# A change to a kernel

A Trainium2 kernel in raw Bass. Each change is traced through the code before it is run; then its result is given, and at the end why.

## The kernel

This version passes the check below. Parts that the changes do not touch are left out, as marked.

~~~python
from contextlib import ExitStack
from dataclasses import dataclass, field
import concourse.bass as bass
from concourse import mybir
F32 = mybir.dt.float32
BF16 = mybir.dt.bfloat16
I32 = mybir.dt.int32
ALU = mybir.AluOpType
ACT = mybir.ActivationFunctionType
AX_X = mybir.AxisListType.X
DVE = mybir.EngineType.DVE
ACTIVATION = mybir.EngineType.Activation
P = 128
CHUNKS = 4
GROUP = CHUNKS * P
WINDOW = 64
# ... lines 17 to 37 left out
SETS = 3
CODE_SETS = 5
EDGE_SLOTS = 4
SUPERS, CAP = 8, 28
# ... lines 42 to 48 stand in the diff
@dataclass
class Pass:
# ... lines 51 to 65 left out
def gnn_kernel(nc, x, src, dst, edge_attr, edge_weight, W1, b1, W2, b2,
               mlp_w1, mlp_b1, mlp_w2, mlp_b2, lin1_w, lin2_w, lin2_b, lin_w, lin_b, out):
    N, F = x.shape
# ... lines 69 to 72 left out
    NC = NG * CHUNKS
# ... lines 74 to 76 left out
    NB = -(-N // P)
# ... lines 78 to 86 left out
    PT = SUPERS * CAP
    PG = PT // CHUNKS
# ... lines 89 to 119 left out
        for i, part in enumerate(spread(TILE_CHUNKS, slots)):
            plan.onehots[start + i] = [(number * TILE_CHUNKS + q, BUILT[number], q) for q in part]
    def place_product(plan, order, start, slots):
        for i, part in enumerate(spread(NB, slots)):
# ... lines 124 to 152 left out
        before = None
# ... lines 154 to 206 left out
    def last_packed(j):
        done = [h for h in range(PG + 1) if h == PG
                or packed_edge(CHUNKS * h) * N / E - SLACK >= (j + 1) * P]
        return min(done)
    PACKED_UPDATES, PACKED_TAIL = {}, []
    at = -1
    for j in range(NB):
        at = max(at + 1, last_packed(j))
        if at < PG:
# ... lines 216 to 221 stand in the diff
        def psum(name, shape):
            return ctx.enter_context(nc.psum_tensor(name, shape, F32))
        def sem(name):
            return ctx.enter_context(nc.semaphore(name))
# ... lines 226 to 231 stand in the diff
        z_nodes = sb("z_nodes", [P, NB, F], stack=early_x)
        W1_sb = sb("W1_sb", [P, H], stack=early_x)
        W2_sb = sb("W2_sb", [P, HM, F], stack=early_x)
        W1_T = sb("W1_T", [P, HM, P], stack=early_x)
        b1_cols = sb("b1_cols", [P, HM, P], stack=early_x)
        early_x.close()
        late_x = ExitStack()
        attr_T = sb("attr_T", [R, 3, GROUP], stack=late_x)
        hidden_T = sb("hidden_T", [P, 2, CHUNKS, P], stack=late_x)
        mlp_w1_sb = sb("mlp_w1_sb", [R, P], stack=late_x)
        mlp_w2_sb = sb("mlp_w2_sb", [P, F], stack=late_x)
        mlp_b1_col = sb("mlp_b1_col", [P, 1], stack=late_x)
        mlp_b2_all = sb("mlp_b2_all", [3, F], stack=late_x)
        b2_split = sb("b2_split", [3, 2, F], BF16, stack=late_x)
        b2_pick = sb("b2_pick", [3, F], stack=late_x)
        b2_parts = sb("b2_parts", [3, F], BF16, stack=late_x)
        b2_ones = sb("b2_ones", [3, P], BF16, stack=late_x)
        lin2_sb = sb("lin2_sb", [P, F], stack=late_x)
# ... lines 250 to 257 stand in the diff
        packed_T = sb("packed_T", [RF, 2, WIDE])
        early = ExitStack()
# ... lines 260 to 305 left out
        inv_count = sb("inv_count", [P, NB])
# ... lines 307 to 315 left out
        z_T = sb("z_T", [P, SETS, P])
        z_row = sb("z_row", [P, SETS, P])
        h2_T = sb("h2_T", [P, SETS, P])
        row_out = sb("row_out", [P, SETS, F])
        x_in = sb("x_in", [P, SETS, F])
        stats2 = sb("stats2", [P, SETS, 6])
        mv2 = sb("mv2", [P, SETS, 2])
        std2 = sb("std2", [P, SETS])
        rstd2 = sb("rstd2", [P, SETS])
        ident = sb("ident", [P, P])
        triangle = sb("triangle", [P, P], BF16)
        ones_b = sb("ones_b", [P, 2], BF16)
        ones = sb("ones", [P, P])
# ... lines 329 to 331 left out
        W12 = sb("W12", [P, F])
        b12_all = sb("b12_all", [P, F])
# ... lines 334 to 339 stand in the diff
        part_i = src_idx[:].rearrange("p g k -> p (g k)")
        iota_lo_i = ring[:].rearrange("p s k f -> p (s k f)").bitcast(I32).rearrange(
# ... lines 342 to 346 left out
        iota_i = z_row[:].rearrange("p s f -> p (s f)")[:, 0:CHUNKS * WINDOW].bitcast(I32)
        step_up, step_over = h2_T[:, 0, :], h2_T[:, 1, :]
        active = table_in[:].rearrange("p s b f -> p (s b f)").bitcast(BF16)[:, 0:NC]
        junk = x_in[:].rearrange("p s f -> p (s f)").bitcast(BF16)
# ... lines 351 to 353 left out
        low_row = row_out[0:1].rearrange("p s f -> p (s f)")[:, 0:NG]
        low_row_i = low_row.bitcast(I32)
        ps_banks = psum("ps_banks", [P, 5, 512])
        ps_count, ps_window = ps_banks[:, 0:4, :], ps_banks[:, 4, 0:WINDOW]
        ps_agg = ps_banks[:, 3:5, :]
        ps_product = psum("ps_product", [P, 512])
        ps_node = psum("ps_node", [P, 512])
        ps_pack = psum("ps_pack", [P, 512])
# ... lines 362 to 404 left out
        table_ready = sem("table_ready")
# ... lines 406 to 411 stand in the diff
        W12_done = sem("W12_done")
        W12_ready = sem("W12_ready")
# ... lines 414 to 441 left out
        flushed = [None] + [sem(f"flushed_{c}") for c in (1, 2, 3)]
# ... lines 443 to 454 left out
        z_ready = [None] + [sem(f"z_ready_{c}") for c in (1, 2, 3)]
        row_ready = [None] + [sem(f"row_ready_{c}") for c in (1, 2, 3)]
        table_stored = sem("table_stored")
        row_stored = [sem(f"row_stored_{b}") for b in range(SETS)]
        x_block = [sem(f"x_block_{b}") for b in range(SETS)]
        mid_stored = [sem(f"mid_stored_{b}") for b in range(SETS)]
# ... lines 461 to 470 left out
        z_row_ready = sem("z_row_ready")
# ... lines 472 to 480 stand in the diff
        v_added = sem("v_added")
        def wait(eng, semaphore, count):
            if not (isinstance(count, int) and count <= 0):
                eng.wait_ge(semaphore, count)
        def hold(eng):
            eng.sem_inc(held, 1)
        def in_set(b):
            return len(range(b, NB, SETS))
        def wait_stored(eng, c):
            for b in range(SETS):
                eng.wait_ge(row_stored[b], 16 * in_set(b) * (c - 1))
        def wait_row_free(eng, c, j):
            b = j % SETS
            wait(eng, row_stored[b], 16 * (in_set(b) * (c - 1) + j // SETS))
# ... lines 495 to 502 left out
        def node_bank(i):
            return ps_count[:, i, :]
        def start_bank(q):
# ... lines 506 to 511 stand in the diff
            eng.wait_ge(flag_ready, 1)
# ... lines 513 to 523 left out
        def _(sp):
# ... lines 525 to 536 left out
                sp.dma_start(to[HALF - 1:HALF, 1, 0:TAIL], row(of[E - TAIL:E])).then_inc(loaded, 16)
            for i in range(PARTS):
# ... lines 539 to 544 stand in the diff
                               (mlp_b2_all[:], mlp_b2.partition_broadcast(3))):
                    sp.dma_start(to, of).then_inc(late_loaded, 16)
                for to, of in ((mlp_b1_col[:], mlp_b1), (lin2_b_col[:], lin2_b)):
                    sp.dma_start(to, column(of), allow_slow_non_contiguous=True).then_inc(late_loaded, 16)
            def store_row(c, j):
                sp.wait_ge(row_ready[c], j + 1)
                n = LAST_ROWS if c == 3 and j == NB - 1 else P
                to = (None, table[2], table[3], out)[c]
                sp.dma_start(to[j * P:j * P + n, :], row_out[0:n, j % SETS, :]
                             ).then_inc(row_stored[j % SETS], 16)
            def load_x(c, j):
                b = j % SETS
                if c == 2:
                    wait(sp, mid_stored[b], 16 * (j // SETS))
                    n = LAST_ROWS if j == NB - 1 else P
                    sp.dma_start(x_in[0:n, b, :], x[j * P:j * P + n, :]).then_inc(x_block[b], 16)
                else:
# ... lines 562 to 567 stand in the diff
            def load_attr(q):
                s = q % EDGE_SLOTS
# ... lines 570 to 603 left out
            def load_attr_T(h):
                s = h % 3
# ... lines 606 to 612 stand in the diff
                    if c == 2:
                        sp.wait_ge(block_used[1], NB * len(KEPT))
                        for b in range(2):
# ... lines 616 to 621 stand in the diff
                            load_table(b)
                    for n in range(SLOT_COUNT[c]):
# ... lines 624 to 635 left out
                        if c == 1 and n - 1 in plan.updates:
                            store_row(1, plan.updates[n - 1])
# ... lines 638 to 651 left out
                    if c == 1:
                        left = [plan.updates[SLOT_COUNT[1] - 1]] if SLOT_COUNT[1] - 1 in plan.updates else []
                        for j in left + plan.tail:
                            store_row(1, j)
                    else:
                        first = NB - len(plan.tail)
                        for j in range(first - 1, NB):
                            if j >= first and j + 1 < NB:
                                load_x(2, j + 1)
                            store_mid(j)
                            store_row(2, j)
                load_x(3, 0)
                for h in range(PG):
                    if h + 2 < PG:
                        load_attr_T(h + 2)
                    if h in PACKED_UPDATES:
                        j = PACKED_UPDATES[h]
                        if j + 1 < NB:
                            load_x(3, j + 1)
# ... lines 671 to 683 stand in the diff
                    store_row(1, j)
                for j in range(NB):
                    load_x(2, j)
                    store_mid(j)
                    store_row(2, j)
# ... lines 689 to 712 left out
            def link(ins):
                chain[0] += 1
                ins.then_inc(pool_chain, 1)
                pool.wait_ge(pool_chain, chain[0])
# ... lines 717 to 822 left out
        def _(act):
# ... lines 824 to 846 left out
            nc.scalar.copy(iota_lo[:], iota_lo_i).then_inc(hist_iota, 1)
            act.wait_ge(weight_T_ready, 2)
            halves(ps_count, angle).then_inc(weight_copied, 1)
# ... lines 850 to 858 left out
            for b in range(NB):
                last = nc.scalar.activation(scratch[:, b, :], nodes[:, b, :], ACT.Square,
                                            bias=minus_mean[:, b:b + 1], accum_out=var[:, b:b + 1])
            last.then_inc(act_chain, 1)
            act.wait_ge(act_chain, 2)
            nc.scalar.activation(std[:], var[:], ACT.Sqrt, bias=eps_col[:, 0:1], scale=1.0 / F
# ... lines 865 to 871 left out
            for q in range(-(-NB // 4)):
                act.wait_ge(table_turned, q + 1)
                n = min(4, NB - 4 * q) * P
                nc.scalar.copy(acc[:, 4 * q * P:4 * q * P + n], start_bank(q)[:, 0:n]
                               ).then_inc(start_ready, 1)
            act.wait_ge(angle_ready, 1)
            nc.scalar.activation(angle[:], angle[:], ACT.Sin, bias=half_pi[:, 0:1],
                                 scale=-6.283185307179586).then_inc(sin_ready, 1)
            act.wait_ge(params_loaded, PARAMS)
            act.wait_ge(W1_turned, 1)
# ... lines 882 to 888 stand in the diff
                    act.wait_ge(block_used[2], NB * (PLAN[2].tiles.index(BUILT[number - 1]) + 1))
# ... lines 890 to 892 left out
                nc.scalar.copy(adjacency[:, b, :, CLEAR:COLS],
                               zeros[:, 0:COLS - CLEAR].unsqueeze(1).to_broadcast([P, 2 * HIGH, COLS - CLEAR])
                               ).then_inc(cleared, 1)
            def chunk_columns(chunks):
                if not chunks:
                    return []
                tile, first = chunks[0][1:]
                at = tile * TILE_CHUNKS + first
                _, columns = nc.values_load_multi_w_load_instructions(
                    chunk_at[0:1, at:at + len(chunks)], engines=[ACTIVATION], min_val=0, max_val=COLS - SPAN,
                    skip_runtime_bounds_check_because="the fast path has been tested for it")
                return columns
# ... lines 905 to 920 left out
            def split_high(c, b):
# ... lines 922 to 924 left out
                nc.scalar.copy(parts[0], source).then_inc(high_ready, 1)
            def split_middle(c, b):
                source, parts = half_blocks(c, b)
                act.wait_ge(rest_ready, SPLITS * (c - 1) + b + 1)
                nc.scalar.copy(parts[1], source).then_inc(middle_ready, 1)
# ... lines 930 to 940 left out
            def pack_out(q):
# ... lines 942 to 948 left out
                for k in range(CHUNKS):
                    wait(act, packed_out, q * CHUNKS + k)
                    nc.scalar.copy(packed_T[:, run % 2, bass.ds(at[k], WINDOW)],
                                   ps_pack[0:RF, k * WINDOW:(k + 1) * WINDOW]).then_inc(packed_out, 1)
            def node_2(j, part, bank):
                b = j % SETS
                if part == 0:
                    act.wait_ge(var2_ready, j + 1)
                    nc.scalar.activation(std2[:, b:b + 1], mv2[:, b, 1:2], ACT.Sqrt, bias=eps_col[:, 0:1]
# ... lines 958 to 961 left out
                if part == 2:
# ... lines 963 to 976 stand in the diff
                nc.scalar.activation(hidden_T[:, slot, :, :], bank.rearrange("p (k e) -> p k e", k=CHUNKS),
                                     ACT.Silu, bias=mlp_b1_col[:, 0:1]).then_inc(hidden_ready, 1)
            def fast_path():
                act.wait_ge(early_done, 1)
# ... lines 981 to 1030 left out
                if last in PLAN[2].updates:
                    for part in range(3):
                        node_2(PLAN[2].updates[last], part, ps_node)
# ... lines 1034 to 1037 left out
                silu(0, 0, hidden_bank(0))
                for h in range(PG):
# ... lines 1040 to 1053 stand in the diff
                    for part in range(3):
                        node_2(j, part, ps_node)
                act.wait_ge(late_loaded, LATE)
                def body(i):
                    for s in range(SLOTS):
                        g = SLOTS * i + s
                        wait(act, edge_turned, g + 1)
                        nc.scalar.copy(attr_T[:, s % 2, :], ps_product[0:R, :]).then_inc(edge_T_ready, 1)
# ... lines 1062 to 1069 stand in the diff
            vec = nc.vector
            chain = [0]
            def link(ins):
                chain[0] += 1
                ins.then_inc(dve_chain, 1)
                dve.wait_ge(dve_chain, chain[0])
# ... lines 1076 to 1080 left out
            vec.memset(ones[:], 1.0)
# ... lines 1082 to 1117 left out
            vec.tensor_tensor_scan(sum_row[:, 1:NC + 1], ones[0:1, 0:1].to_broadcast([1, NC]), total_row, 0.0,
                                   ALU.mult, ALU.add).then_inc(sums_ready, 1)
# ... lines 1120 to 1138 left out
            vec.tensor_scalar(degree[:], inv_count[:], 1.0, None, ALU.add).then_inc(degree_ready, 1)
            dve.wait_ge(root_ready, 1)
            link(vec.reciprocal(dinv[:], dinv[:]))
            dve.wait_ge(std_ready, 1)
            link(vec.reciprocal(row_scale[:], std[:]))
            link(vec.tensor_tensor(row_scale[:], row_scale[:], dinv[:], ALU.mult))
            dve.wait_ge(z_nodes_ready, 1)
            for i in range(PARTS):
                zi = z_nodes[:, i * BP:(i + 1) * BP, :]
                vec.scalar_tensor_tensor(
                    out=zi, in0=zi, scalar=0.0,
                    in1=row_scale[:, i * BP:(i + 1) * BP].unsqueeze(2).to_broadcast([P, BP, F]),
                    op0=ALU.max, op1=ALU.mult).then_inc(table_ready, 1)
            dve.wait_ge(disorder_summed, 1)
            link(vec.tensor_reduce(wrong[:], ps_pack[0:1, NB:NB + 2], AX_X, ALU.add))
            link(vec.tensor_scalar(wrong[:], wrong[:], 0.0, None, ALU.is_equal))
            dve.wait_ge(slack_ready, 1)
            link(vec.tensor_reduce(excess[:], slack[:], AX_X, ALU.max))
            link(vec.scalar_tensor_tensor(out=fast[:], in0=excess[:], scalar=0.0, in1=wrong[:],
# ... lines 1158 to 1164 stand in the diff
            def tiled(v):
                return v.rearrange("p (t c) -> p t c", c=TILE_CHUNKS)
# ... lines 1167 to 1172 left out
            link(vec.tensor_scalar(code_f, code_T[:], float(SPAN), float(CODE_ONE), ALU.mult, ALU.add))
            dve.wait_ge(chunk_bases_spread, 1)
            link(vec.tensor_tensor(tiled(column), of_tiles(fields[:, 0, 0:NC]), tiled(ps_node[:, 0:NT]), ALU.subtract))
            inner = tiled(column)[:, :, 0:TILE_CHUNKS - 1]
            link(vec.tensor_tensor(shared, of_tiles(fields[:, 0, 0:NC])[:, :, 0:TILE_CHUNKS - 1],
                                   ps_product[:, 0:NT - TILES].rearrange("p (t c) -> p t c", t=TILES), ALU.is_equal))
            link(vec.scalar_tensor_tensor(out=shared, in0=inner, scalar=float(1 - SPAN), in1=shared,
                                          op0=ALU.add, op1=ALU.mult))
            link(vec.tensor_tensor(inner, inner, shared, ALU.subtract))
            link(vec.tensor_tensor(code_f, code_f, column, ALU.add))
            link(vec.tensor_copy(code_T[:], code_f))
            link(vec.tensor_scalar(code_T[:], code_T[:], 16, None, ALU.logical_shift_left))
            first = of_tiles(fields[0:1, 0, 0:NC])
            vec.tensor_tensor(tiled(chunk_at[:]), first, first[:, :, 0:1].to_broadcast([1, TILES, TILE_CHUNKS]),
                              ALU.subtract)
            vec.tensor_copy(tile_at[:].unsqueeze(2), first[:, :, 0:1]).then_inc(codes_ready, 1)
# ... lines 1189 to 1198 left out
            vec.scalar_tensor_tensor(out=angle[:], in0=angle[:], scalar=-1.0, in1=angle[:],
                                     op0=ALU.mult, op1=ALU.max).then_inc(angle_ready, 1)
# ... lines 1201 to 1208 left out
            dve.wait_ge(W12_ready, 1)
            dve.wait_ge(start_ready, -(-NB // 4))
            dve.sem_inc(early_done, 1)
# ... lines 1212 to 1264 left out
            def read_packed(run):
# ... lines 1266 to 1268 left out
                vec.tensor_copy(packed_base[:], ps_pack[:, 128:128 + CAP]).then_inc(packed_bases, 1)
# ... lines 1270 to 1275 left out
            def columns(j):
                return acc[:, j * P:(j + 1) * P]
            def node_1(j, part, bank):
                b = j % SETS
                if part == 0:
                    wait_acc()
                    vec.tensor_scalar(z_T[:, b, :], columns(j), 1.0, None, ALU.mult).then_inc(z_ready[1], 1)
                if part == 1:
                    dve.wait_ge(y_done, j + 1)
                    vec.scalar_tensor_tensor(out=z_row[:, b, :], in0=bank[:, 0:F], scalar=dinv[:, j:j + 1],
                                             in1=b12_all[:], op0=ALU.mult, op1=ALU.add).then_inc(z_scaled, 1)
                    wait_row_free(dve, 1, j)
                    dve.wait_ge(z_scaled, j + 1)
                    vec.tensor_scalar(row_out[:, b, :], z_row[:, b, :], dinv[:, j:j + 1], None, ALU.mult
                                      ).then_inc(row_ready[1], 1)
# ... lines 1291 to 1293 left out
            def node_2(j, part, bank):
                b = j % SETS
                zb, xb = z_row[:, b, :], x_in[:, b, :]
                if part == 0:
                    wait_acc()
                    vec.tensor_scalar(z_T[:, b, :], columns(j), 1.0, None, ALU.mult).then_inc(z_ready[2], 1)
                    dve.wait_ge(z_ready[2], j + 1)
                    acc_done(vec.tensor_scalar(columns(j), zeros[:], 1.0, None, ALU.mult), acc_reset[2], j + 1)
                if part == 1:
                    dve.wait_ge(turned, j + 1)
                    wait(dve, z_turned, j - SETS + 1)
                    vec.scalar_tensor_tensor(out=zb, in0=bank[:, 0:F], scalar=dinv[:, j:j + 1], in1=b2_all[:],
                                             op0=ALU.mult, op1=ALU.add).then_inc(z_summed, 1)
                    dve.wait_ge(z_summed, 2 * j + 1)
                    dve.wait_ge(x_block[b], 16 * (j // SETS + 1))
                    vec.tensor_tensor(xb, xb, zb, ALU.add).then_inc(z_summed, 1)
# ... lines 1310 to 1313 left out
                if part == 2:
                    dve.wait_ge(std2_ready, j + 1)
                    vec.reciprocal(rstd2[:, b:b + 1], std2[:, b:b + 1]).then_inc(rstd2_ready, 1)
# ... lines 1317 to 1338 stand in the diff
                dve.wait_ge(late_loaded, LATE)
                high, middle = b2_split[:, 0, :], b2_split[:, 1, :]
# ... lines 1341 to 1345 left out
                link(vec.tensor_scalar(b2_pick[:], high, ident[0:3, 0:1], None, ALU.mult))
                link(vec.scalar_tensor_tensor(out=b2_pick[:], in0=middle, scalar=ident[0:3, 1:2], in1=b2_pick[:],
                                              op0=ALU.mult, op1=ALU.add))
                vec.scalar_tensor_tensor(out=b2_parts[:], in0=mlp_b2_all[:], scalar=ident[0:3, 2:3], in1=b2_pick[:],
                                         op0=ALU.mult, op1=ALU.add).then_inc(bias_ready, 1)
            def fast_path():
# ... lines 1352 to 1409 left out
                def packed_message(h):
# ... lines 1411 to 1413 left out
                    for k in range(CHUNKS):
                        last = vec.scalar_tensor_tensor(
                            out=ring[:, s, k, :], in0=ps_filter[:, h % 2, k * P:(k + 1) * P],
                            scalar=packed_cut[:, CHUNKS * h + k:CHUNKS * h + k + 1], in1=ring[:, s, k, :],
                            op0=ALU.mult, op1=ALU.mult)
                    last.then_inc(message_ready, 1)
                def packed_flush(h):
                    _, at = nc.values_load_multi_w_load_instructions(
                        packed_base_i[0:1, CHUNKS * h:CHUNKS * (h + 1)], engines=[DVE], min_val=0, max_val=N - 1,
                        skip_runtime_bounds_check_because="a packed tile's first dst is a node")
                    dve.wait_ge(summed[3], h + 1)
                    for k in range(CHUNKS):
                        wait_acc()
                        to = acc[:, bass.ds(at[k], WINDOW)]
                        acc_done(vec.tensor_tensor(to, to, ps_agg[:, h % 2, k * WINDOW:(k + 1) * WINDOW], ALU.add),
                                 flushed[3], CHUNKS * h + k + 1)
                dve.wait_ge(late_loaded, LATE)
# ... lines 1431 to 1450 stand in the diff
                chain[0] = links_before
# ... lines 1452 to 1456 left out
                def message(i, s):
# ... lines 1458 to 1460 left out
                    for k in range(CHUNKS):
                        last = vec.scalar_tensor_tensor(
                            out=ring[:, s, k, :], in0=ps_filter[:, s % 2, k * P:(k + 1) * P],
                            scalar=fields[:, 2, bass.ds(g * CHUNKS + k, 1)],
                            in1=ring[:, s, k, :], op0=ALU.mult, op1=ALU.mult)
                    last.then_inc(message_ready, 1)
                def general_windows(c, g, s):
                    wait(dve, window_moved, g * (NW + 1) + (c - 1) * NG * (NW + 1))
                    vec.tensor_copy(iota_w[:], iota_f[:]).then_inc(window_moved, 1)
                    with dve.Fori(0, NW) as w:
# ... lines 1471 to 1478 left out
                        vec.tensor_tensor(to, to, ps_agg[:, s % 2, 0:WINDOW], ALU.add).then_inc(flushed[c], 1)
                        vec.tensor_scalar(iota_w[:], iota_w[:], float(WINDOW), None, ALU.add
                                          ).then_inc(window_moved, 1)
                for c in (1, 2, 3):
# ... lines 1483 to 1491 left out
                                stage_indices(c, g + SLOTS, s)
# ... lines 1493 to 1500 stand in the diff
                            else:
                                (node_1, node_2)[c - 1](j, part, ps_node)
# ... lines 1503 to 1506 left out
        def _(pe):
            mm, turn = nc.tensor.matmul, nc.tensor.transpose
            def rows_turned(tile, ps, semaphore):
                for t in range(2):
                    for k in range(CHUNKS):
                        last = turn(ps[:, t, k * HALF:(k + 1) * HALF], tile[:, t, k * P:(k + 1) * P],
                                    ident[0:HALF, 0:HALF])
# ... lines 1514 to 1526 left out
            first = fields[0:1, 0, 0:NC]
# ... lines 1528 to 1551 left out
            mm(ps_pack[0:1, NB:NB + 2], ones[:, 0:1], disorder[:], start=True, stop=True).then_inc(disorder_summed, 1)
# ... lines 1553 to 1560 left out
            for b in range(NB):
# ... lines 1562 to 1566 left out
                last = turn(start_bank(q)[:, b % 4 * P:(b % 4 + 1) * P], z_nodes[:, b, :], ident[:])
# ... lines 1568 to 1570 left out
            for lo, hi, ps in ((0, 512, ps_count[:, 0, :]), (512, NC, ps_count[:, 1, 0:NC - 512])):
                last = mm(ps, triangle[:], active[:, lo:hi], start=True, stop=True)
# ... lines 1573 to 1575 left out
            for m in range(HM):
                last = turn(ps_node[:, m * P:(m + 1) * P], W1_sb[:, m * P:(m + 1) * P], ident[:])
            last.then_inc(W1_turned, 1)
            pe.wait_ge(W1_T_ready, 1)
            pe.wait_ge(b1_ready, 1)
            for ps, left in ((ps_product[:, 0:F], W1_T), (ps_product[:, F:2 * F], b1_cols)):
# ... lines 1582 to 1587 stand in the diff
                pe.wait_ge(gathered[s], rows_gathered(c, n))
                wait(pe, flushed[c], n)
                for k in range(CHUNKS):
                    last = mm(ps_window, ring[:, s, k, :], onehot[:, n % 2, k, :],
                              start=(k == 0), stop=(k == CHUNKS - 1))
                last.then_inc(summed[c], 1)
            def count_chunk(m, tile, q):
# ... lines 1595 to 1598 left out
                for half in range(2):
                    last = mm(chunk_banks(m)[:, half, :], left(m),
                              code_onehot[:, m % CODE_SETS, half * HIGH * SPAN:(half + 1) * HIGH * SPAN],
                              start=True, stop=(q == 0))
                for half in range(2) if q else ():
                    shared = code_onehot[:, (m - 1) % CODE_SETS, half * HIGH * SPAN:(half + 1) * HIGH * SPAN]
                    last = mm(chunk_banks(m)[:, half, :].rearrange("p (b n) -> p b n", n=SPAN)[:, :, 0], left(m - 1),
# ... lines 1606 to 1640 left out
            def node_1(j, part, bank):
                b = j % SETS
                if part == 0:
                    pe.wait_ge(z_ready[1], j + 1)
                    if bank is ps_node:
                        wait(pe, acc_reset[1], j)
                    mm(bank[:, 0:F], z_T[:, b, :], W12[:], start=True, stop=True).then_inc(y_done, 1)
                if part == 1:
                    pe.wait_ge(row_ready[1], j + 1)
                    turn(bank[:, P:2 * P], row_out[:, b, :], ident[:]).then_inc(y_T_done, 1)
            def node_2(j, part, bank):
                b = j % SETS
                if part == 0:
                    pe.wait_ge(z_ready[2], j + 1)
                    if bank is ps_node:
                        wait(pe, row_ready[2], j)
                    turn(bank[:, 0:P], z_T[:, b, :], ident[:]).then_inc(turned, 1)
                if part == 1:
                    pe.wait_ge(z_row_ready, j + 1)
                    turn(bank[:, P:2 * P], z_row[:, b, :], ident[:]).then_inc(z_turned, 1)
# ... lines 1661 to 1678 stand in the diff
                   b2_parts[:].unsqueeze(1).to_broadcast([3, CHUNKS, F]), start=True, stop=False)
                wait(pe, hidden_ready, g + 1)
                for k in range(CHUNKS):
                    last = mm(ps_filter[:, slot, k * P:(k + 1) * P], hidden_T[:, slot, k, :],
                              mlp_w2_sb[:], start=False, stop=(k == CHUNKS - 1))
                last.then_inc(filter_ready, 1)
            def fast_path():
                pe.wait_ge(early_done, 1)
                for c in (1, 2):
                    plan = PLAN[c]
                    node = (node_1, node_2)[c - 1]
                    if c == 2:
                        pe.wait_ge(flushed[1], SLOT_COUNT[1])
# ... lines 1692 to 1736 left out
                def hidden(h):
                    pe.wait_ge(attr_T_loaded[h % 3], 16 * (h // 3 + 1))
                    wait(pe, hidden_ready, h - 1)
                    mm(hidden_bank(h), mlp_w1_sb[:], attr_T[:, h % 3, :], start=True, stop=True).then_inc(hidden_done, 1)
                def sum_packed(h):
                    pe.wait_ge(message_ready, h + 1)
                    pe.wait_ge(onehot_ready[3], h + 1)
                    wait(pe, flushed[3], CHUNKS * (h - 1))
                    for k in range(CHUNKS):
                        last = mm(ps_agg[:, h % 2, k * WINDOW:(k + 1) * WINDOW], ring[:, h % SLOTS, k, :],
                                  onehot[:, h % 2, k, :], start=True, stop=True)
                    last.then_inc(summed[3], 1)
                pe.wait_ge(bias_ready, 1)
                pe.wait_ge(tile_added[2], TILES)
                pe.wait_ge(flushed[2], SLOT_COUNT[2])
                pe.wait_ge(packed_read, SUPERS)
                def unused_products(bank, count):
                    for _ in range(count):
                        mm(ps_agg[:, bank, 0:COLS], table_parts[:, 0, 0, :], adjacency[:, 0, 0, :],
                           start=True, stop=True)
                hidden(0)
# ... lines 1758 to 1784 stand in the diff
                for c in (1, 2, 3):
                    if c == 3:
                        pe.wait_ge(bias_ready, 1)
                    def body(i):
                        for s in range(SLOTS):
                            g = SLOTS * i + s
                            if c == 3:
# ... lines 1792 to 1797 left out
                                for k in range(CHUNKS):
                                    last = turn(ps_product[0:R, k * P:(k + 1) * P], edge_in[:, s, k, 0:R], ident[:])
# ... lines 1800 to 1802 left out
                                mm(ps_pack[:], mlp_w1_sb[:], attr_T[:, s % 2, :], start=True, stop=True
# ... lines 1804 to 1809 left out
                            with pe.Fori(0, NW) as w:
                                wait(pe, onehot_ready[c], g * NW + w + 1)
                                for k in range(CHUNKS):
                                    last = mm(ps_agg[:, s % 2, 0:WINDOW], ring[:, s, k, :], onehot[:, s % 2, k, :],
                                              start=(k == 0), stop=(k == CHUNKS - 1))
# ... lines 1815 to 1822 stand in the diff
                            else:
                                (node_1, node_2)[c - 1](j, part, ps_node)
# ... lines 1825 to 1828 left out
def kernel(**inputs):
# ... lines 1830 to 1835 left out
    for name in _INS:
        a = _np.ascontiguousarray(inputs[name])
        arrays[f"in_{name}_dram"] = a
        args.append(nc.dram_tensor(f"in_{name}_dram", a.shape, _mybir.dt.from_np(a.dtype), kind="ExternalInput").ap())
# ... lines 1840 to 1844 left out
~~~

## The check

Each version is built for the chip and then run in the instruction-level simulator with its race detector on. The run must end, and the outputs must be finite and agree with the reference within bounds. A version can fail by a data race, a semaphore race, a deadlock, NaN or inf, wrong values, a read of memory that it has not written, or a refusal by the build. The simulator fills memory that was never written with NaN and refuses most reads of bytes that still belong to an earlier tile. The race detector takes semaphore waits and drains, with what follows from them, as order. Queue order serves between TensorE's matmuls and transposes, except in the row-tile case below; on another engine it does not order a compute instruction's write after an earlier compute instruction's read, whatever the distance. It also counts as data races, when nothing orders them, two engines on one PSUM bank and 32-partition quadrant, reads included; two matmuls from different row tiles of one tiling mode into one bank and quadrant; and two Pool instructions in which different Q7 cores both read or both write the same 16 partitions, the cores being counted from each operand's start partition. A wait on an engine's compute instruction covers its earlier compute instructions. Most reads of SBUF or PSUM bytes last written under another tensor's name are refused, padding included.

## Change 1, to the kernel above

~~~diff
--- before.py
+++ after.py
@@ -42,7 +42,6 @@
 PACK_SLACK = 128
 FIRST_PACK = 9
 WARM_UP = 24
-KEEP_WARM = 6
 CODE_ONE = 0x3F80
 ROUND = 1.5 * 2.0 ** 23
 FIELDS = 3
@@ -216,6 +215,7 @@
             PACKED_UPDATES[at] = j
         else:
             PACKED_TAIL.append(j)
+    assert len(PACKED_TAIL) <= 2
     with ExitStack() as ctx:
         def sb(name, shape, dt=F32, stack=ctx):
             return stack.enter_context(nc.sbuf_tensor(name, shape, dt))
@@ -226,6 +226,7 @@
         table = [None] + [nc.dram_tensor(f"node_table_{c}", [NB * P, F], F32, kind="Internal").ap()
                           for c in (1, 2, 3)]
         x_mid = nc.dram_tensor("x_mid", [NB * P, F], F32, kind="Internal").ap()
+        inv_rows = nc.dram_tensor("inv_rows", [NB, P], F32, kind="Internal").ap()
         kept_tiles = nc.dram_tensor("kept_tiles", [len(KEPT), P, NB * COLS], BF16, kind="Internal").ap()
         packed_attr = nc.dram_tensor("packed_attr", [R, PT * P], F32, kind="Internal").ap()
         early_x = ExitStack()
@@ -250,8 +251,7 @@
         lin2_b_col = sb("lin2_b_col", [P, 1], stack=late_x)
         lin_sb = sb("lin_sb", [P, F], stack=late_x)
         lin_b_all = sb("lin_b_all", [P, F], stack=late_x)
-        scale_diag = sb("scale_diag", [P, P], stack=late_x)
-        scale_all = sb("scale_all", [P, P], stack=late_x)
+        scale_in = sb("scale_in", [P, SETS, P], stack=late_x)
         iota_f = sb("iota_f", [P, CHUNKS, WINDOW], stack=late_x)
         iota_w = sb("iota_w", [P, CHUNKS, WINDOW], stack=late_x)
         late_x.close()
@@ -334,6 +334,7 @@
         b1_col = sb("b1_col", [P, HM])
         b2_all = sb("b2_all", [P, F])
         lin1_sb = sb("lin1_sb", [P, F])
+        inv_out = x_in[0:NB, SETS - 1, :]
         packed_rel, packed_cut = packed_dst[:, 0, :], packed_dst[:, 1, :]
         test_row = packed_dst[0:1].rearrange("p f t -> p (f t)")
         dst_T = pack_at
@@ -406,6 +407,9 @@
         table_turned = sem("table_turned")
         start_ready = sem("start_ready")
         early_done = sem("early_done")
+        inv_ready = sem("inv_ready")
+        inv_turned = sem("inv_turned")
+        inv_stored = sem("inv_stored")
         W1_turned = sem("W1_turned")
         W1_T_ready = sem("W1_T_ready")
         b1_ready = sem("b1_ready")
@@ -472,9 +476,6 @@
         z_turned = sem("z_turned")
         h2_ready = sem("h2_ready")
         xf_done = sem("xf_done")
-        diag_ready = sem("diag_ready")
-        scale_done = sem("scale_done")
-        scale_ready = sem("scale_ready")
         u_done = sem("u_done")
         u_ready = sem("u_ready")
         v_done = sem("v_done")
@@ -506,6 +507,10 @@
             return (ps_agg[:, 0, :], ps_agg[:, 1, :], ps_count[:, 0, :], ps_count[:, 1, :])[q % 4]
         def chunk_banks(m):
             return ps_count[:, m % 2 * 2:m % 2 * 2 + 2, 0:HIGH * SPAN]
+        def u_bank(j):
+            return (ps_pack if j in PACKED_TAIL[1:] else ps_node)[:, 0:P]
+        def v_bank(j):
+            return ps_count[:, 0 if j in PACKED_TAIL[1:] else 2, 0:F]
         def hidden_bank(h):
             return (ps_product[:], ps_pack[:])[h % 2]
         def branch(eng, fast_path, general_path):
@@ -539,6 +544,9 @@
                 sp.wait_ge(table_ready, i + 1)
                 sp.dma_start(table[1][i * BP * P:(i + 1) * BP * P, :].rearrange("(b p) f -> p b f", p=P),
                              z_nodes[:, i * BP:(i + 1) * BP, :]).then_inc(table_stored, 16)
+            def store_inverse():
+                sp.wait_ge(early_done, 1)
+                sp.dma_start(inv_rows, inv_out).then_inc(inv_stored, 16)
             def late_params():
                 for to, of in ((mlp_w1_sb[:], mlp_w1), (mlp_w2_sb[:], mlp_w2), (lin2_sb[:], lin2_w),
                                (lin_sb[:], lin_w), (lin_b_all[:], lin_b.partition_broadcast(P)),
@@ -562,6 +570,7 @@
                     sp.wait_ge(mid_stored[b], 16 * in_set(b))
                     wait(sp, row_ready[3], j - SETS + 1)
                     sp.dma_start(x_in[:, b, :], x_mid[j * P:(j + 1) * P, :]).then_inc(x_block[b], 16)
+                    sp.dma_start(scale_in[:, b, :], inv_rows[j, :].partition_broadcast(P)).then_inc(x_block[b], 16)
             def store_mid(j):
                 sp.wait_ge(z_summed, 2 * (j + 1))
                 sp.dma_start(x_mid[j * P:(j + 1) * P, :], x_in[:, j % SETS, :]).then_inc(mid_stored[j % SETS], 16)
@@ -606,7 +615,7 @@
                 wait(sp, hidden_done, h - 2)
                 sp.dma_start(attr_T[:, s, :], packed_attr[:, h * GROUP:(h + 1) * GROUP]).then_inc(attr_T_loaded[s], 16)
             def fast_path():
-                sp.wait_ge(early_done, 1)
+                store_inverse()
                 for c in (1, 2):
                     plan = PLAN[c]
                     before = -1
@@ -616,6 +625,7 @@
                             sp.wait_ge(tile_kept[b], 16 * PARTS * len([t for t in range(len(KEPT)) if t % 2 == b]))
                         for i in range(PARTS):
                             load_tile(LOADED[0], i)
+                        sp.wait_ge(inv_stored, 16)
                         load_x(2, 0)
                         wait_stored(sp, 2)
                         for b in range(2):
@@ -671,13 +681,13 @@
                         if j:
                             store_row(3, j - 1)
                 first = NB - len(PACKED_TAIL)
-                store_row(3, first - 1)
-                for j in PACKED_TAIL:
-                    if j + 1 < NB:
-                        load_x(3, j + 1)
+                for j in PACKED_TAIL[1:]:
+                    load_x(3, j)
+                for j in range(first - 1, NB):
                     store_row(3, j)
             def general_path():
-                sp.wait_ge(early_done, 1)
+                store_inverse()
+                sp.wait_ge(inv_stored, 16)
                 sp.wait_ge(table_stored, 16 * PARTS)
                 late_params()
                 for j in range(NB):
@@ -882,7 +892,9 @@
             nc.scalar.copy(W1_T[:], ps_node[:, 0:H].rearrange("p (m i) -> p m i", m=HM)).then_inc(W1_T_ready, 1)
             act.wait_ge(W12_done, 1)
             nc.scalar.copy(W12[:], ps_product[:, 0:F])
-            nc.scalar.copy(b12_all[:], ps_product[:, F:2 * F]).then_inc(W12_ready, 1)
+            nc.scalar.copy(b12_all[:], ps_product[:, F:2 * F])
+            act.wait_ge(inv_turned, 1)
+            nc.scalar.copy(inv_out, ps_pack[0:NB, 0:P]).then_inc(W12_ready, 1)
             def clear(number):
                 b = buffer_of(1 if number <= len(KEPT) else 2, BUILT[number])
                 if number > len(KEPT):
@@ -963,14 +975,10 @@
                     act.wait_ge(xf_done, j + 1)
                     wait_row_free(act, 2, j)
                     nc.scalar.copy(row_out[:, b, :], bank[:, 2 * P:2 * P + F]).then_inc(row_ready[2], 1)
-            def node_3(j, part):
-                if part == 0:
-                    act.wait_ge(scale_done, j + 1)
-                    nc.scalar.copy(scale_all[:], ps_count[:, 2, P:2 * P]).then_inc(scale_ready, 1)
-                if part == 1:
-                    act.wait_ge(u_done, j + 1)
-                    nc.scalar.activation(z_row[:, j % SETS, :], ps_node[:, 0:P], ACT.Silu, bias=lin2_b_col[:, 0:1]
-                                         ).then_inc(u_ready, 1)
+            def node_3(j):
+                act.wait_ge(u_done, j + 1)
+                nc.scalar.activation(z_row[:, j % SETS, :], u_bank(j), ACT.Silu, bias=lin2_b_col[:, 0:1]
+                                     ).then_inc(u_ready, 1)
             def silu(g, slot, bank):
                 wait(act, filter_ready, g - 1)
                 wait(act, hidden_done, g + 1)
@@ -1040,14 +1048,11 @@
                     if h + 1 < PG:
                         silu(h + 1, (h + 1) % 2, hidden_bank(h + 1))
                     if h - 1 in PACKED_UPDATES:
-                        node_3(PACKED_UPDATES[h - 1], 1)
-                    if h in PACKED_UPDATES:
-                        node_3(PACKED_UPDATES[h], 0)
+                        node_3(PACKED_UPDATES[h - 1])
                 if PG - 1 in PACKED_UPDATES:
-                    node_3(PACKED_UPDATES[PG - 1], 1)
+                    node_3(PACKED_UPDATES[PG - 1])
                 for j in PACKED_TAIL:
-                    node_3(j, 0)
-                    node_3(j, 1)
+                    node_3(j)
             def general_path():
                 act.wait_ge(early_done, 1)
                 for j in range(NB):
@@ -1062,8 +1067,7 @@
                         silu(g, s % 2, ps_pack[:])
                 sweep(act, body)
                 for j in range(NB):
-                    node_3(j, 0)
-                    node_3(j, 1)
+                    node_3(j)
             branch(act, fast_path, general_path)
         @block.vector
         def _(dve):
@@ -1158,7 +1162,7 @@
                                           op0=ALU.is_le, op1=ALU.mult))
             vec.tensor_copy(fast_i[:], fast[:]).then_inc(flag_ready, 1)
             link(vec.tensor_scalar(inv_count[:], inv_count[:], 1.0, None, ALU.max))
-            link(vec.reciprocal(inv_count[:], inv_count[:]))
+            vec.reciprocal(inv_count[:], inv_count[:]).then_inc(inv_ready, 1)
             dve.wait_ge(src_copied, 1)
             def of_tiles(v):
                 return v[:, 0:SC * TILES].rearrange("p (t c) -> p t c", c=SC)[:, :, 0:TILE_CHUNKS]
@@ -1317,22 +1321,17 @@
                     dve.wait_ge(rstd2_ready, j + 1)
                     vec.tensor_scalar(zb, xb, mv2[:, b, 0:1], rstd2[:, b:b + 1], ALU.subtract, ALU.mult
                                       ).then_inc(z_row_ready, 1)
-            def diagonal(j):
-                wait(dve, scale_done, j)
-                vec.tensor_scalar(scale_diag[:], ident[:], inv_count[:, j:j + 1], None, ALU.mult).then_inc(diag_ready, 1)
             def node_3(j, part):
                 b = j % SETS
                 if part == 0:
-                    dve.wait_ge(scale_ready, j + 1)
+                    dve.wait_ge(x_block[b], 16 * in_set(b) + 32 * (j // SETS + 1))
                     wait_acc()
-                    vec.tensor_tensor(z_T[:, b, :], columns(j), scale_all[:], ALU.mult).then_inc(z_ready[3], 1)
+                    vec.tensor_tensor(z_T[:, b, :], columns(j), scale_in[:, b, :], ALU.mult).then_inc(z_ready[3], 1)
                 if part == 1:
                     dve.wait_ge(v_done, j + 1)
                     wait_row_free(dve, 3, j)
-                    vec.tensor_tensor(row_out[:, b, :], ps_count[:, 2, 0:F], lin_b_all[:], ALU.add
-                                      ).then_inc(v_added, 1)
+                    vec.tensor_tensor(row_out[:, b, :], v_bank(j), lin_b_all[:], ALU.add).then_inc(v_added, 1)
                     dve.wait_ge(v_added, j + 1)
-                    dve.wait_ge(x_block[b], 16 * (in_set(b) + j // SETS + 1))
                     vec.tensor_tensor(row_out[:, b, :], row_out[:, b, :], x_in[:, b, :], ALU.add
                                       ).then_inc(row_ready[3], 1)
             def split_bias():
@@ -1431,20 +1430,18 @@
                 for h in range(PG):
                     packed_onehot(h)
                     packed_message(h)
-                    if h - 1 in PACKED_UPDATES:
-                        node_3(PACKED_UPDATES[h - 1], 1)
-                    if h in PACKED_UPDATES:
-                        diagonal(PACKED_UPDATES[h])
                     if h:
                         packed_flush(h - 1)
                     if h in PACKED_UPDATES:
                         node_3(PACKED_UPDATES[h], 0)
+                    if h - 1 in PACKED_UPDATES:
+                        node_3(PACKED_UPDATES[h - 1], 1)
+                packed_flush(PG - 1)
+                for j in PACKED_TAIL:
+                    node_3(j, 0)
                 if PG - 1 in PACKED_UPDATES:
                     node_3(PACKED_UPDATES[PG - 1], 1)
-                packed_flush(PG - 1)
                 for j in PACKED_TAIL:
-                    diagonal(j)
-                    node_3(j, 0)
                     node_3(j, 1)
             links_before = chain[0]
             def general_path():
@@ -1493,8 +1490,6 @@
                     sweep(dve, body)
                     last_acc[0] = (flushed[c], NG * NW)
                     for j in range(NB):
-                        if c == 3:
-                            diagonal(j)
                         for part in range(2 if c == 3 else 3):
                             if c == 3:
                                 node_3(j, part)
@@ -1582,6 +1577,8 @@
                 for m in range(HM):
                     last = mm(ps, left[:, m, :], W2_sb[:, m, :], start=(m == 0), stop=(m == HM - 1))
             last.then_inc(W12_done, 1)
+            pe.wait_ge(inv_ready, 1)
+            turn(ps_pack[0:NB, 0:P], inv_count[:], ident[:]).then_inc(inv_turned, 1)
             def sum_window(c, n):
                 s = n % SLOTS
                 pe.wait_ge(onehot_ready[c], n + 1)
@@ -1661,18 +1658,16 @@
                 if part == 2:
                     pe.wait_ge(h2_ready, j + 1)
                     mm(bank[:, 2 * P:2 * P + F], h2_T[:, b, :], lin1_sb[:], start=True, stop=True).then_inc(xf_done, 1)
-            def scales(j):
-                pe.wait_ge(diag_ready, j + 1)
-                wait(pe, row_ready[3], j)
-                mm(ps_count[:, 2, P:2 * P], ones[:], scale_diag[:], start=True, stop=True).then_inc(scale_done, 1)
             def node_3(j, part):
                 b = j % SETS
                 if part == 0:
                     pe.wait_ge(z_ready[3], j + 1)
-                    mm(ps_node[:, 0:P], lin2_sb[:], z_T[:, b, :], start=True, stop=True).then_inc(u_done, 1)
+                    wait(pe, u_ready, j)
+                    mm(u_bank(j), lin2_sb[:], z_T[:, b, :], start=True, stop=True).then_inc(u_done, 1)
                 if part == 1:
                     pe.wait_ge(u_ready, j + 1)
-                    mm(ps_count[:, 2, 0:F], z_row[:, b, :], lin_sb[:], start=True, stop=True).then_inc(v_done, 1)
+                    wait(pe, row_ready[3], j - SETS + 1 if j in PACKED_TAIL else j)
+                    mm(v_bank(j), z_row[:, b, :], lin_sb[:], start=True, stop=True).then_inc(v_done, 1)
             def edge_filter(g, slot):
                 wait(pe, message_ready, g - 1)
                 mm(ps_filter[:, slot, :].rearrange("p (k f) -> p k f", k=CHUNKS), b2_ones[:],
@@ -1758,27 +1753,24 @@
                 for h in range(PG):
                     if h + 1 < PG:
                         hidden(h + 1)
-                    if h - 1 in PACKED_UPDATES:
-                        node_3(PACKED_UPDATES[h - 1], 0)
                     if h == 0:
                         unused_products(1, WARM_UP)
                         pe.wait_ge(row_ready[2], NB)
                     edge_filter(h, h % 2)
                     if h - 1 in PACKED_UPDATES:
+                        node_3(PACKED_UPDATES[h - 1], 0)
+                    if h:
+                        sum_packed(h - 1)
+                    if h - 1 in PACKED_UPDATES:
                         node_3(PACKED_UPDATES[h - 1], 1)
-                    if h:
-                        wait(pe, flushed[3], CHUNKS * (h - 2))
-                        unused_products((h - 1) % 2, KEEP_WARM)
-                        sum_packed(h - 1)
-                    if h in PACKED_UPDATES:
-                        scales(PACKED_UPDATES[h])
                 if PG - 1 in PACKED_UPDATES:
                     node_3(PACKED_UPDATES[PG - 1], 0)
+                sum_packed(PG - 1)
+                if PG - 1 in PACKED_UPDATES:
                     node_3(PACKED_UPDATES[PG - 1], 1)
-                sum_packed(PG - 1)
                 for j in PACKED_TAIL:
-                    scales(j)
                     node_3(j, 0)
+                for j in PACKED_TAIL:
                     node_3(j, 1)
             def general_path():
                 pe.wait_ge(early_done, 1)
@@ -1815,8 +1807,6 @@
                                 last.then_inc(summed[c], 1)
                     sweep(pe, body)
                     for j in range(NB):
-                        if c == 3:
-                            scales(j)
                         for part in range((2, 3, 2)[c - 1]):
                             if c == 3:
                                 node_3(j, part)
~~~

### Trace

1. Diff inventory, in order.
- `KEEP_WARM` is removed, and `assert len(PACKED_TAIL) <= 2` is added.
- New DRAM tensor `inv_rows` [NB, P]. `scale_diag` and `scale_all` give way to `scale_in` [P, 3, P] in `late_x`. `inv_out` is a view of `x_in[0:NB, 2, :]`.
- New semaphores `inv_ready`, `inv_turned`, `inv_stored`; the three of the diagonal path go.
- `u_bank`: `ps_node`, or `ps_pack` for the second tail block. `v_bank`: `ps_count` bank 2, or bank 0 for the second tail block.
- SP: `store_inverse`, an `inv_stored` wait, a second DMA on `x_block[b]` in pass 3, and new tail order.
- ACT: copy of `ps_pack[0:NB, 0:P]` to `inv_out`; `node_3` has one part.
- DVE: `inv_ready` replaces a link; `node_3` multiplies by `scale_in`; new order of flush, part 0, part 1, and of the tail.
- PE: a transpose of `inv_count`; `scales` removed; new waits in `node_3`; new order; the warming products in the loop removed.

2. Is the inverse chain complete? DVE does `vec.reciprocal(inv_count[:], inv_count[:]).then_inc(inv_ready, 1)`, PE waits 1 and turns [P, NB] with `ident[:]` into [NB, P]. ACT waits `inv_turned` 1 and copies with `W12_ready`. DVE waits `W12_ready` and raises `early_done`; SP waits that before `sp.dma_start(inv_rows, inv_out)`. Each hop has its wait, and the moved increment on `W12_ready` still covers `W12` and `b12_all`. DVE raises `inv_ready` before it waits `W12_ready`, so no cycle arises. The dropped link loses nothing: the remaining printed reader of the reciprocal is PE.

3. Does the transpose hit a live `ps_pack`? The printed early DVE reader is `tensor_reduce(wrong[:], ps_pack[0:1, NB:NB + 2], ...)`, which precedes `inv_ready`. ACT's earlier work is covered by PE's `W1_T_ready` wait. Later printed DVE reads ahead of `early_done` use `ps_node` and `ps_product`. Lines 1167 to 1172, 1189 to 1198 and 1201 to 1208 are left out. Fast-path use of `ps_pack` by PE follows `early_done`. ACT may read PSUM, and the write is fp32 to SBUF at partition 0, so both operands are legal.

4. Is `x_in` slot 2 free? `junk` views the same tensor; its users are left out. The first x load, `load_x(2, 0)`, follows `sp.wait_ge(inv_stored, 16)` in the fast path, and the general path waits at its start. Loads into slot 2 come later on the same SP. The DRAM reads of `inv_rows` are behind that wait too.

5. Space and overlay of `scale_in`: growth is 512 B inside `late_x`, which shares bytes with `early_x` and with `packed_T`. The new SP write in `load_x(3, 0)` comes after the parameter loads and the first `attr_T` loads into the same overlay; the exact waits stand in left-out lines 638 to 651. `attr_T` reads packed rows that must have been stored out of `packed_T` first. In the general path `table_stored` and `early_done` precede the write. Names: `scale_in` is written by the DMA before DVE reads it, all 128 partitions through `partition_broadcast(P)`.

6. `x_block` arithmetic. Pass 2 leaves 16·in_set(b). Pass 3 adds 32 per block; DVE part 0 waits `16 * in_set(b) + 32 * (j // SETS + 1)`. For j=0: base+32, exactly both DMAs. For j=3: base+64; its load waited `row_ready[3]` ≥ 1, and row 0 is raised after DVE passed base+32. Two DMAs share one count, but only the full sum is awaited, so no partial value passes. Part 1 reads `x_in` on the same engine after part 0's wait.

7. Main loop, update at h, block j. DVE at h: message(h), flush(h-1), part 0. PE at h+1: filter, u after `z_ready[3]` ≥ j+1 and `u_ready` ≥ j, `sum_packed(h)`, then v after `u_ready` ≥ j+1 and `row_ready[3]` ≥ j. DVE at h+1: message, flush(h), possibly part 0 of j+1, then part 1 of j. If updates are adjacent, part 0 of j+1 needs x(j+1), which SP loaded at update j. PE's v(j) does not depend on part 0 of j+1. There is no cycle. Removing `wait(pe, flushed[3], CHUNKS * (h - 2))` is harmless because `sum_packed` repeats that bound.

8. Slots. z_T[j%3] is overwritten after DVE has done part 1 of j-3, whose v_done follows u(j-3). z_row[j%3] is written by ACT after u_done j+1, issued on PE behind v(j-3); TensorE matmuls complete in program order, as the Trainium skill's TensorE page states. Both hold.

9. Tail with blocks t and t+1. u(t) uses `ps_node` after `u_ready` ≥ t. u(t+1) uses `ps_pack`, last read by silu(55) (PG=56), covered by PE's `hidden_ready` ≥ 56. v(t+1) uses bank 0; if that bank is `ps_filter`'s, its last read is covered by `message_ready` 56 in `sum_packed(55)`. SP loads x(t+1) after `row_ready[3]` ≥ t-1, and DVE has rows up to t-2 done by then, so part 0 of t+1 is reached. Row t+1 needs slot row t-2, which SP stored at the last update.

10. v(t) writes bank 2 after waiting only `row_ready[3]` ≥ t-2. Does anything order it after DVE's read of v(t-1)? PE waits `z_ready[3]` ≥ t+1. If the last update is before PG-1, DVE ran part 1 of t-1 inside the loop, before part 0 of t, so that wait covers the read. If the update sits exactly at PG-1, DVE runs part 0 of t and t+1 first and reads v(t-1) after them; PE could then write bank 2 beside the read. Membership of PG-1 depends on `packed_edge` and `SLACK`, which are left out. At roughly N/56 nodes per group, one certain slot is hit only by chance.

11. General path: DVE order is part 0, part 1 per block, so `z_ready[3]` ≥ j+1 covers the read of v(j-1) in bank 2 as well. `ps_pack` for u(t+1) was last read by silu, whose results PE has consumed.

12. Values: out[m, n] of the old product ones·diag equals inv_count[n, j] on every partition; row j of `inv_rows` holds the same 128 values. The results agree.

13. Weighing: the one open fault is bank 2 at the first tail block, live only if an update falls on PG-1; next come unseen users of `junk`. The riskiest new access otherwise is the DMA into `scale_in`, closed by the doubled count in part 0. The forecast is a pass, with a data race as the alternative.

Verdict before the run: it passes the check (chance of passing: 75 in 100).

### Result

The version failed with a data race.

~~~text
PsumBankConflict: PSUM bank conflict (core 0): PE WRITE(ps_banks) and the earlier DVE READ(ps_banks) both use PSUM bank 2, partitions 0-31, and nothing orders them: the earlier instruction is DVE instruction #2753 and engine PE is only synchronized with DVE instructions through #2752.
Prior Instruction I-29380 : DVE TensorTensor wait:S[row_stored_1]>=752 out=[dt.float32@row_out_set+128:[[384, 128], [1, 128]]] in=[dt.float32@ps_banks_set+1024:[[2560, 128], [1, 128]], dt.float32@lin_b_all_set:[[128, 128], [1, 128]]] op=AluOpType.add  update:S[v_added]++1
Current Instruction I-45157 :  PE Matmult wait:S[row_ready_3]>=45 out=[dt.float32@ps_banks_set+1024:[[2560, 128], [1, 128]]] in=[dt.float32@lin_sb_set:[[128, 128], [1, 128]], dt.float32@z_row_set+256:[[384, 128], [1, 128]]] start_tensor_calc=True stop_tensor_calc=True tile_size=(128, 128) tile_position=(0, 0)  update:S[v_done]++1
~~~

## Trying a fix

Step 10 found it: the matmul's `row_ready_3` >= 45 with `z_row` slot 2 is j = 47, the first tail block; the TensorTensor's `row_stored_1` >= 752 is block 46, updated at PG-1. The shortened wait suits only `PACKED_TAIL[1:]`, whose `v_bank` is bank 0.

~~~diff
--- before.py
+++ after.py
@@ -1667,5 +1667,5 @@
                 if part == 1:
                     pe.wait_ge(u_ready, j + 1)
-                    wait(pe, row_ready[3], j - SETS + 1 if j in PACKED_TAIL else j)
+                    wait(pe, row_ready[3], j - SETS + 1 if j in PACKED_TAIL[1:] else j)
                     mm(v_bank(j), z_row[:, b, :], lin_sb[:], start=True, stop=True).then_inc(v_done, 1)
             def edge_filter(g, slot):
~~~

Block 47 now waits for `row_ready[3]` >= 47, which follows DVE's read of block 46 in bank 2. DVE reaches that row after the tail's part 0 and needs only v(46), already issued, and an earlier stored row, so no cycle arises. A second tail block keeps the shorter wait because bank 0 is its own. The remaining risk is a hidden fault in the overlay of `scale_in` or in the general path. Chance of passing: 87 in 100.

The patched version passed the check.

With the full count restored for the first tail block alone, the race is gone; the patched version was not run on a chip. The patch cures the fault: v(47) now follows DVE's read of block 46. It also holds v(47) until row 46 is complete, while a second tail block keeps the shorter wait in bank 0. DVE's tail was another place to mend: with part 1 of block 46 back ahead of part 0 of block 47, PE's wait for `z_ready[3]` ≥ 48 would cover the read. That was not run. The pass proves no other hunk by itself.

## Why change 1 failed

The check counts PE and DVE on one PSUM bank and quadrant as a race unless ordered, and the Trainium skill's PSUM page agrees: the overlap raises `PSUM_COLLISION`, and readers mostly get wrong data. Both blocks also use the same bytes, `ps_count[:, 2, 0:F]`, so a write of v(47) that lands before the read gives row 46 wrong values even without a collision. The failed version was not run on a chip. Before the change, `scales` waited `row_ready[3]` ≥ j, and DVE ran the PG-1 part 1 ahead of any tail part 0.

The trace in hindsight. Step 10 reached the exact pair, then set it aside with "one certain slot is hit only by chance", and step 13 forecast a pass.

That estimate was never worked out. N is not printed, but by the message and the `assert` NB is 48 or 49, so about 110 nodes fall to each of the 56 groups, fewer than P = 128. Most groups therefore carry an update: `at = max(at + 1, last_packed(j))` places blocks 0 to 46, 47 updates, in 56 slots. If the nodes spread evenly over the groups, slot 55 was more likely filled than not; `packed_edge` and `SLACK`, which decide it, are left out. The code also keeps explicit `if PG - 1 in PACKED_UPDATES` branches on PE, ACT and DVE, and the diff moves the DVE branch behind the tail's part 0 in one hunk while it relaxes PE's wait in another. The patched version restores only the wait, and the new order of the tail stays.

To carry over. When a change moves a PSUM read behind the signal that used to cover it, or loosens the writer's wait, list for each bank the last reader and the increment that follows it, and treat an explicitly coded boundary branch as live unless the code or the sizes rule it out.
